# A change to a kernel

A Trainium2 kernel in Tile for eight cores. Each change is traced through the code before it is run; then its result is given, and at the end why.

## The inputs

From the reference program:

~~~python
kernel_name = 'mk_adj_resnorm_d4_adj_r2_82d9f9'
~~~

The reference program's inputs, by name, type and shape, before any split over the cores:

~~~text
x: bfloat16 [4096, 64]
adj: bfloat16 [4096, 4096]
L0_gnn_weight: bfloat16 [64, 64]
L0_gnn_bias: bfloat16 [64]
L1_gnn_W1: bfloat16 [64, 64]
L1_gnn_wih1: bfloat16 [192, 64]
L1_gnn_whh1: bfloat16 [192, 64]
L1_gnn_bih1: bfloat16 [192]
L1_gnn_bhh1: bfloat16 [192]
L1_gnn_W2: bfloat16 [64, 64]
L1_gnn_wih2: bfloat16 [192, 64]
L1_gnn_whh2: bfloat16 [192, 64]
L1_gnn_bih2: bfloat16 [192]
L1_gnn_bhh2: bfloat16 [192]
L2_gnn_W: bfloat16 [64, 64]
L3_gnn_W: bfloat16 [64, 128]
~~~

## The kernel

This version passes the check below.

~~~python
import ml_dtypes
import numpy as np
import concourse.bass as bass
import concourse.tile as tile
from concourse import mybir
DT = mybir.dt
ALU = mybir.AluOpType
AF = mybir.ActivationFunctionType
AX = mybir.AxisListType
ET = mybir.EngineType
NB = 8
CUT = 100.0
EPS = 1e-5
def input_shard_spec():
    return {"adj": (("core_a", "core_b", "hbm"), None)}
def kernel(tc, ins, outs):
    nc = tc.nc
    bf, f32, i16 = DT.bfloat16, DT.float32, DT.int16
    x, adj = ins["x"], ins["adj"]
    out = outs[0]
    pe = nc.tensor
    eye = np.eye(128, dtype=np.float32)
    tri = np.zeros((128, 128), dtype=np.float32)
    for p in range(128):
        tri[p, :p] = -128.0
    cen = np.kron(np.eye(2), np.eye(64) - 1.0 / 64.0).astype(np.float32)
    sel = np.zeros((128, 512), dtype=np.float32)
    for row, slot in ((0, 0), (1, 1), (2, 2), (3, 0), (4, 1), (5, 3)):
        sel[row, 128 * slot : 128 * slot + 128] = 1.0
    consts_np = np.concatenate(
        [eye, tri, np.full((128, 128), -128.0, np.float32), -128.0 * eye, cen, sel], axis=1
    ).astype(ml_dtypes.bfloat16)
    consts_d = nc.inline_tensor(consts_np, name="consts_np")
    with (
        tc.sbuf_pool(name="big", bufs=1) as big,
        tc.sbuf_pool(name="l0", bufs=5) as l0,
        tc.sbuf_pool(name="l0g", bufs=8) as l0g,
        tc.sbuf_pool(name="lw", bufs=2) as lw,
        tc.psum_pool(name="ps", bufs=1) as psp,
    ):
        banks = [psp.tile([128, 512], f32, name=f"bank{i}") for i in range(8)]
        consts = big.tile([128, 1152], bf, name="consts")
        ident = consts[:, 0:128]
        triw = consts[:, 128:256]
        onesw = consts[:, 256:384]
        m128 = consts[:, 384:512]
        cenw = consts[:, 512:640]
        selw = consts[:, 640:1152]
        nc.scalar.preload_act_table(AF.Abs_reciprocal_sqrt)
        xall = big.tile([128, NB, 256], bf, name="xall")
        adjr = [big.tile([128, 4, 512], bf, name=f"adjr{a}") for a in range(NB)]
        adjv = adj[:, :].rearrange("(p q) c -> p q c", q=4)
        sync_order = tc.manual_schedule(engines={ET.SP})
        sync_order.__enter__()
        nc.sync.dma_start(out=consts[:, 0:512], in_=consts_d[:, 0:512])
        def load_adj(a):
            nc.sync.dma_start(out=adjr[a][:], in_=adjv[:, :, 512 * a : 512 * a + 512])
        load_adj(7)
        load_adj(6)
        nc.sync.dma_start(out=consts[:, 512:1152], in_=consts_d[:, 512:1152])
        nc.sync.dma_start(out=xall[:], in_=x[:, :].rearrange("(a p t) f -> p a (t f)", a=NB, p=128))
        load_adj(5)
        xown = big.tile([128, 4, 64], bf, name="xown")
        pid = nc.gpsimd.partition_id()
        nc.gpsimd.dma_start(
            out=xown[:], in_=x[bass.ds(pid * 512, 512), :].rearrange("(p t) f -> p t f", t=4)
        )
        zt = big.tile([128, 512], bf, name="zt")
        nc.vector.memset(zt[:], 0.0)
        ones64 = big.tile([128, 64], bf, name="ones64")
        nc.vector.memset(ones64[:], 1.0)
        epst = big.tile([128, 1], f32, name="epst")
        nc.vector.memset(epst[:], EPS)
        gath = [[big.tile([128, NB, 128], bf, name=f"gath{k}{c}") for c in range(2)] for k in range(5)]
        adjT = [big.tile([128, 4, 512], bf, name=f"adjT{a}") for a in range(NB)]
        def bd_load(name, n, src):
            t = big.tile([128, n, 128], bf, name=name)
            nc.gpsimd.memset(t[:], 0.0)
            for h in range(2):
                s = slice(64 * h, 64 * h + 64)
                nc.sync.dma_start(out=t[s, :, s], in_=src)
            return t
        one = lambda w: w[:, :].unsqueeze(1)
        w0 = bd_load("w0", 1, one(ins["L0_gnn_weight"]))
        w2 = bd_load("w2", 1, one(ins["L2_gnn_W"]))
        load_adj(4)
        w3 = bd_load("w3", 2, ins["L3_gnn_W"][:, :].rearrange("o (s f) -> o s f", s=2))
        b0 = big.tile([128, 1], f32, name="b0")
        b0r = big.tile([128, 1], bf, name="b0r")
        for h in range(2):
            nc.sync.dma_start(
                out=b0r[64 * h : 64 * h + 64, :], in_=ins["L0_gnn_bias"][:].rearrange("(f o) -> f o", o=1)
            )
        nc.gpsimd.tensor_copy(b0[:], b0r[:])
        load_adj(3)
        gru_in = []
        for k in (1, 2):
            wih = bd_load(f"wih{k}", 3, ins[f"L1_gnn_wih{k}"][:, :].rearrange("(g o) f -> o g f", g=3))
            whh = bd_load(f"whh{k}", 3, ins[f"L1_gnn_whh{k}"][:, :].rearrange("(g o) f -> o g f", g=3))
            load_adj(4 - 2 * k)
            wd = bd_load(f"W{k}", 1, one(ins[f"L1_gnn_W{k}"]))
            bt = big.tile([128, 2, 64], bf, name=f"bt{k}")
            nc.gpsimd.memset(bt[:], 0.0)
            for i, nm in ((0, "bih"), (3, "bhh")):
                for h in range(2):
                    nc.sync.dma_start(
                        out=bt[i : i + 3, h, :], in_=ins[f"L1_gnn_{nm}{k}"][:].rearrange("(g f) -> g f", g=3)
                    )
            if k == 1:
                load_adj(1)
            gru_in.append((wd, wih, whh, bt))
        sync_order.__exit__(None, None, None)
        def bview(i, n):
            return banks[i][:].bitcast(bf)[:, 0:n]
        def mm(o, lhsT, rhs, start, stop):
            pe.matmul(o, lhsT=lhsT, rhs=rhs, start=start, stop=stop, skip_group_check=True)
        w02T = big.tile([128, 256], bf, name="w02T")
        w02c = big.tile([128, 256], bf, name="w02c")
        w0c, w2c = w02c[:, 0:128], w02c[:, 128:256]
        w3c = big.tile([128, 2, 128], bf, name="w3c")
        gru = []
        prep = []
        def prep_a():
            ps = bview(7, 256)
            pe.transpose(ps[:, 0:128], w0[:, 0, :], ident)
            pe.transpose(ps[:, 128:256], w2[:, 0, :], ident)
            nc.vector.tensor_copy(w02T[:], ps)
        def prep_b():
            ps = banks[7][:, 0:256]
            mm(ps[:, 0:128], w02T[:, 0:128], cenw, True, True)
            mm(ps[:, 128:256], w02T[:, 128:256], cenw, True, True)
            nc.vector.tensor_copy(w02c[:], ps)
        def prep_c():
            ps = banks[7][:, 0:256]
            mm(ps[:, 0:128], w3[:, 0, :], cenw, True, True)
            mm(ps[:, 128:256], w3[:, 1, :], cenw, True, True)
            nc.vector.tensor_tensor(w3c[:, 0, :], ps[:, 0:128], cenw, op=ALU.add)
            nc.vector.tensor_copy(w3c[:, 1, :], ps[:, 128:256])
        prep += [prep_a, prep_b, prep_c]
        for k in range(2):
            wd, wih, whh, bt = gru_in[k]
            wihT = big.tile([128, 384], bf, name=f"wihT{k}")
            wh = big.tile([128, 3, 128], bf, name=f"wh{k}")
            WT = big.tile([128, 128], bf, name=f"WT{k}")
            wi = big.tile([128, 3, 128], bf, name=f"wi{k}")
            gru.append((wi, wh, bt))
            def p1(wih=wih, wihT=wihT):
                ps = bview(7, 384)
                for g in range(3):
                    pe.transpose(ps[:, 128 * g : 128 * g + 128], wih[:, g, :], ident)
                nc.vector.tensor_copy(wihT[:], ps)
            def p2(whh=whh, wh=wh):
                ps = bview(7, 384)
                for g in range(3):
                    pe.transpose(ps[:, 128 * g : 128 * g + 128], whh[:, g, :], ident)
                nc.scalar.copy(wh[:].rearrange("p g o -> p (g o)"), ps)
            def p3(wd=wd, WT=WT):
                ps = bview(7, 128)
                pe.transpose(ps, wd[:, 0, :], ident)
                nc.vector.tensor_copy(WT[:], ps)
            def p4(WT=WT, wihT=wihT, wi=wi):
                ps = banks[7][:, 0:384]
                mm(ps, WT[:], wihT[:], True, True)
                nc.scalar.copy(wi[:].rearrange("p g o -> p (g o)"), ps)
            prep += [p1, p2, p3, p4]
        vl0 = l0.tile([128, 512], bf, name="vl")
        nc.gpsimd.memset(vl0[:], 0.0)
        nc.gpsimd.memset(vl0[0:1, :], -CUT)
        vl = {0: vl0}
        M, S2, V, W, G = {}, {}, {}, {}, {}
        agg0 = banks[5][:, 0:256]
        def tr(k, t):
            a = NB - 1 - k
            i = (2 * k + t // 2) % 3
            if t == 0:
                M[k] = l0.tile([128, 4, 512], bf, name="m")
                S2[k] = l0.tile([128, 2, 512], bf, name="s2")
                V[k] = l0.tile([128, 512], bf, name="v")
                W[k] = l0.tile([128, 4, 512], i16, name="w")
            pt = bview(i, 1024).rearrange("p (t n) -> p t n", t=2)
            for q in range(4):
                o = 256 * (q % 2) + 128 * (q // 2)
                pe.transpose(pt[:, t % 2, o : o + 128], adjr[a][:, q, t::4], ident)
            if t % 2 == 1:
                dst = adjT[a][:, t - 1 : t + 1, :]
                if t == 3 and k % 2 == 0:
                    nc.vector.tensor_copy(dst, pt)
                else:
                    nc.scalar.copy(dst, pt)
        def mask(k, tp):
            a = NB - 1 - k
            m = M[k]
            nc.vector.tensor_scalar(
                m[:, 2 * tp : 2 * tp + 2, :], adjT[a][:, 2 * tp : 2 * tp + 2, :], 0.0, None, op0=ALU.not_equal
            )
            nc.vector.tensor_tensor(S2[k][:, tp, :], m[:, 2 * tp, :], m[:, 2 * tp + 1, :], op=ALU.add)
            if tp == 1:
                eng = nc.vector if k in (0, NB - 1) else nc.gpsimd
                eng.tensor_tensor(V[k][:], S2[k][:, 0, :], S2[k][:, 1, :], op=ALU.add)
                if k < NB - 1:
                    vl[k + 1] = l0.tile([128, 512], bf, name="vl")
                    nc.gpsimd.tensor_tensor(vl[k + 1][:], vl[k][:], V[k][:], op=ALU.add)
        def chain(k, t, bank, base):
            ch = banks[bank][:]
            if base:
                mm(ch, onesw, vl[k][:], True, False)
                mm(ch, triw, V[k][:], False, True)
                if t == 1:
                    mm(ch, m128, S2[k][:, 1, :], False, True)
            else:
                mm(ch, m128, M[k][:, t + 1, :], False, True)
            if t != 0:
                G[k, t] = l0g.tile([128, 512], i16, name="g")
                nc.scalar.activation(G[k, t][:], ch, AF.Relu)
        def gate(k, t, bank):
            if t != 0:
                nc.vector.tensor_tensor(
                    W[k][:, t, :].bitcast(bf), G[k, t][:].bitcast(bf), M[k][:, t, :], op=ALU.mult
                )
            else:
                nc.vector.scalar_tensor_tensor(
                    W[k][:, t, :], banks[bank][:], 0.0, M[k][:, t, :], op0=ALU.max, op1=ALU.mult
                )
        def agg(k):
            a = NB - 1 - k
            for t in reversed(range(4)):
                for h in range(2):
                    mm(
                        agg0[64 * h : 64 * h + 64, :], xall[:, a, 64 * t : 64 * t + 64],
                        W[k][:, t, 256 * h : 256 * h + 256].bitcast(bf),
                        k == 0 and t == 3, k == NB - 1 and t == 0,
                    )
        CH = (3, 4, 6)
        order = {ET.PE, ET.Activation, ET.DVE}
        with tc.manual_schedule(engines=order):
            for _ in range(5):
                mm(banks[7][:], zt[:, 0:128], zt[:], True, True)
            for t in range(4):
                tr(0, t)
            mask(0, 0)
            mask(0, 1)
            for t in range(4):
                tr(1, t)
            mask(1, 0)
            steps = {}
            for k in range(6):
                for i in range(4):
                    steps[4 * k + 3 * i] = [(k, 3 - i, CH[k % 3], i == 0)]
            b6, b7 = (3, 1), (4, 2)
            for u, st in (
                (24, [(6, 3, b6[0], True)]),
                (25, [(6, 1, b6[1], True)]),
                (27, [(6, 2, b6[0], False)]),
                (28, [(6, 0, b6[1], False), (7, 3, b7[0], True)]),
                (29, [(7, 1, b7[1], True)]),
                (30, [(7, 2, b7[0], False)]),
                (31, [(7, 0, b7[1], False)]),
            ):
                steps[u] = steps.get(u, []) + st
            late = {u: [] for u in range(40)}
            for u, st in steps.items():
                for k, t, bank, base in st:
                    late[u + (1 if t == 0 or u >= 24 else 2)].append((k, t, bank))
            aggs = {4 * k + 12: k for k in range(5)} | {31: 5, 32: 6, 33: 7}
            for u in range(34):
                for st in steps.get(u, []):
                    chain(*st)
                for st in late[u]:
                    gate(*st)
                if u in aggs:
                    agg(aggs[u])
                kk, t = u // 4 + 2, u % 4
                if kk < NB:
                    tr(kk, t)
                if t == 0 and kk - 1 < NB:
                    mask(kk - 1, 1)
                if t == 3 and kk < NB:
                    mask(kk, 0)
                if u >= 19 and prep:
                    prep.pop(0)()
        PN, TF, GT, AG = (4, 6), (4, 6), (2, 3), (0, 1)
        DPS = 7
        cs = [slice(0, 128), slice(128, 256)]
        with (
            tc.collective(
                replica_groups=[list(range(8))], shared_outs=[g[:] for gg in gath for g in gg], sems=10
            ) as cc,
            tc.manual_schedule(engines={ET.PE}),
        ):
            pairs = [(a, t) for a in range(NB) for t in range(4)]
            left = list(pairs)
            def fill(n):
                for _ in range(n):
                    if left:
                        a, t = left.pop(0)
                        for h in range(2):
                            mm(
                                banks[DPS][64 * h : 64 * h + 64, 0:256], ones64[:],
                                adjT[a][:, t, 256 * h : 256 * h + 256], (a, t) == (0, 0), not left,
                            )
                    else:
                        mm(banks[5][:, 0:256], zt[:, 0:128], zt[:, 0:256], True, True)
            def pn(c):
                return banks[PN[c]][:, 0:128]
            def tf(c, i=0):
                return banks[TF[c]][:].bitcast(bf)[:, 512 + 128 * i : 640 + 128 * i]
            def gt(c, i):
                return banks[GT[c]][:, 128 * i : 128 * i + 128]
            def ag(c):
                return banks[AG[c]][:, 0:128]
            def to_feat(node, c, dst, i=0, eng=None):
                pe.transpose(tf(c, i), node, ident)
                nc.scalar.copy(dst, tf(c, i))
            def layer_norm(c, outs_):
                ss = lw.tile([128, 2], f32, name=f"ss{c}")
                for h in range(2):
                    sq = lw.tile([128, 64], bf, name=f"sq{c}{h}")
                    v = pn(c)[:, 64 * h : 64 * h + 64]
                    nc.scalar.activation(sq[:], v, AF.Square, accum_out=ss[:, h : h + 1])
                rs = lw.tile([128, 2], f32, name=f"rs{c}")
                nc.scalar.activation(rs[:], ss[:], AF.Abs_reciprocal_sqrt, bias=epst[:], scale=1.0 / 64.0)
                pv = pn(c).rearrange("p (h f) -> p h f", h=2)
                for o, ex in outs_:
                    sc = rs
                    if ex is not None:
                        sc = lw.tile([128, 2], f32, name=f"rse{c}")
                        nc.vector.tensor_tensor(sc[:], rs[:], ex, op=ALU.mult)
                    nc.vector.tensor_tensor(
                        o.rearrange("p (h f) -> p h f", h=2), pv,
                        sc[:].unsqueeze(2).to_broadcast([128, 2, 64]), op=ALU.mult,
                    )
            def send(k, c, payload):
                cc.remote_dma_broadcast_einops(
                    gath[k][c][:], payload, remote_sem=cc.sems[2 * k + c], repeat="R p f -> S p R f"
                )
            def recv(k):
                for c in range(2):
                    cc.wait_inc(cc.sems[2 * k + c], 16, acquire=[gath[k][c][:]])
            def spmm(k, p, c, start, stop, part=range(NB)):
                for a in part:
                    for t in range(2):
                        for h in range(2):
                            mm(
                                ag(c)[64 * h : 64 * h + 64, :], gath[k][p][:, a, 64 * t : 64 * t + 64],
                                adjT[a][:, 2 * p + t, 256 * h + 128 * c : 256 * h + 128 * c + 128],
                                start and (a, t) == (0, 0), stop and (a, t) == (NB - 1, 1),
                            )
            def node(name):
                return big.tile([128, 2, 128], bf, name=name)
            def feat(name):
                return big.tile([128, 256], bf, name=name)
            xoT = feat("xoT")
            xown2 = xown[:].rearrange("p (c h) f -> p c (h f)", c=2)
            for c in range(2):
                pe.transpose(tf(c), xown2[:, c, :], ident)
                nc.vector.tensor_scalar(xoT[:, cs[c]], tf(c), b0[:], None, op0=ALU.add)
            agg0s = feat("agg0s")
            for c in range(2):
                (nc.scalar.mul if c else nc.vector.tensor_scalar_mul)(
                    agg0s[:, cs[c]], agg0[:, cs[c]], float(2.0 ** (127 - CUT))
                )
            x1, x1T = node("x1"), feat("x1T")
            for c in range(2):
                mm(pn(c), xoT[:, cs[c]], cenw, True, False)
                mm(pn(c), agg0s[:, cs[c]], w0c, False, True)
            for c in range(2):
                layer_norm(c, [(x1[:, c, :], None)])
                send(0, c, x1[:, c, :])
            recv(0)
            fill(6)
            for c in range(2):
                to_feat(x1[:, c, :], c, x1T[:, cs[c]])
            def gru_pre(k, c, hT):
                wi, wh, bt = gru[k]
                mm(banks[GT[c]][:], bt[:].rearrange("o h f -> o (h f)"), selw, True, False)
                for i in (0, 1, 3):
                    mm(gt(c, i), wh[:, min(i, 2), :], hT[:, cs[c]], False, i == 3)
            def evac(c):
                ags = lw.tile([128, 128], bf, name=f"ags{c}")
                nc.vector.tensor_copy(ags[:], ag(c))
                return ags
            def gru_post(k, c, hT, ags):
                wi, wh, bt = gru[k]
                for i in (0, 2, 1):
                    mm(gt(c, i), wi[:, i, :], ags[:], False, True)
                r = lw.tile([128, 128], f32, name=f"r{c}")
                nc.scalar.activation(r[:], gt(c, 0), AF.Sigmoid)
                z = lw.tile([128, 128], bf, name=f"z{c}")
                nc.scalar.activation(z[:], gt(c, 1), AF.Sigmoid)
                omz = lw.tile([128, 128], bf, name=f"omz{c}")
                nc.scalar.activation(omz[:], gt(c, 1), AF.Sigmoid, scale=-1.0)
                t1 = lw.tile([128, 128], f32, name=f"t1{c}")
                nc.vector.tensor_tensor(t1[:], r[:], gt(c, 3), op=ALU.mult)
                t2 = lw.tile([128, 128], f32, name=f"t2{c}")
                nc.vector.tensor_tensor(t2[:], t1[:], gt(c, 2), op=ALU.add)
                zx = lw.tile([128, 128], bf, name=f"zx{c}")
                nc.vector.tensor_tensor(zx[:], z[:], hT[:, cs[c]], op=ALU.mult)
                n = lw.tile([128, 128], bf, name=f"n{c}")
                nc.scalar.activation(n[:], t2[:], AF.Tanh)
                t3 = lw.tile([128, 128], bf, name=f"t3{c}")
                nc.vector.tensor_tensor(t3[:], omz[:], n[:], op=ALU.mult)
                return t3, zx
            for c in range(2):
                gru_pre(0, c, x1T)
            fill(4)
            for c in range(2):
                spmm(0, 0, c, True, False)
            spmm(0, 1, 0, False, True)
            ags = evac(0)
            spmm(0, 1, 1, False, False, range(0, 5))
            tz = [gru_post(0, 0, x1T, ags)]
            spmm(0, 1, 1, False, True, range(5, NB))
            tz.append(gru_post(0, 1, x1T, evac(1)))
            fill(4)
            h1, h1T = node("h1"), feat("h1T")
            for c in range(2):
                t3, zx = tz[c]
                mm(pn(c), zx[:], ident, True, False)
                mm(pn(c), t3[:], ident, False, True)
                nc.vector.tensor_scalar(h1[:, c, :], pn(c), 0.0, None, op0=ALU.max)
                send(1, c, h1[:, c, :])
                fill(4)
            recv(1)
            for c in range(2):
                to_feat(h1[:, c, :], c, h1T[:, cs[c]])
            for c in range(2):
                gru_pre(1, c, h1T)
            fill(len(left))
            deg = big.tile([128, 256], f32, name="deg")
            rdeg = big.tile([128, 256], f32, name="rdeg")
            dcl = big.tile([128, 256], f32, name="dcl")
            dsq = big.tile([128, 256], f32, name="dsq")
            dinv = big.tile([128, 256], f32, name="dinv")
            dinvb = big.tile([128, 256], bf, name="dinvb")
            nc.vector.tensor_scalar(deg[:], banks[DPS][:, 0:256], 1.0, None, op0=ALU.add)
            for c in range(2):
                nc.vector.reciprocal(rdeg[:, cs[c]], deg[:, cs[c]])
            nc.vector.tensor_scalar(dcl[:], deg[:], 1e-35, None, op0=ALU.max)
            nc.scalar.activation(dsq[:], dcl[:], AF.Abs_reciprocal_sqrt)
            nc.vector.scalar_tensor_tensor(dinv[:], deg[:], 0.0, dsq[:], op0=ALU.is_gt, op1=ALU.mult)
            nc.vector.tensor_copy(dinvb[:], dinv[:])
            dnode = big.tile([128, 2, 2], f32, name="dnode")
            for c in range(2):
                spmm(1, 0, c, True, False)
            spmm(1, 1, 0, False, True)
            for c in range(2):
                pe.transpose(tf(c, 1), dinvb[:, cs[c]], ident)
                nc.vector.tensor_copy(dnode[:, c, :], tf(c, 1).rearrange("p (h f) -> p h f", h=2)[:, :, 0])
            ags = evac(0)
            spmm(1, 1, 1, False, False, range(0, 5))
            tz = [gru_post(1, 0, h1T, ags)]
            spmm(1, 1, 1, False, True, range(5, NB))
            tz.append(gru_post(1, 1, h1T, evac(1)))
            x2, y2, x2T, y2T = node("x2"), node("y2"), feat("x2T"), feat("y2T")
            for c in range(2):
                mm(pn(c), x1T[:, cs[c]], cenw, True, False)
            fill(4)
            for c in range(2):
                t3, zx = tz[c]
                hp = lw.tile([128, 128], bf, name=f"hp{c}")
                nc.vector.tensor_tensor(hp[:], t3[:], zx[:], op=ALU.add)
                hr = lw.tile([128, 128], bf, name=f"hr{c}")
                nc.vector.tensor_scalar(hr[:], hp[:], 0.0, None, op0=ALU.max)
                mm(pn(c), hr[:], cenw, False, True)
                fill(2)
            for c in range(2):
                layer_norm(c, [(y2[:, c, :], dnode[:, c, :]), (x2[:, c, :], None)])
                send(2, c, y2[:, c, :])
            recv(2)
            fill(4)
            for c in range(2):
                to_feat(y2[:, c, :], c, y2T[:, cs[c]])
                to_feat(x2[:, c, :], c, x2T[:, cs[c]], i=1)
            fill(6)
            def tail(k, scale, w):
                for c in range(2):
                    spmm(k, 0, c, k != 2, False)
                a = [lw.tile([128, 128], bf, name=f"ags{c}") for c in range(2)]
                spmm(k, 1, 0, False, True)
                nc.vector.tensor_tensor(a[0][:], ag(0), scale[:, cs[0]], op=ALU.mult)
                spmm(k, 1, 1, False, False, range(0, 5))
                mm(pn(0), a[0][:], w, False, True)
                spmm(k, 1, 1, False, True, range(5, NB))
                nc.vector.tensor_tensor(a[1][:], ag(1), scale[:, cs[1]], op=ALU.mult)
                fill(2)
                mm(pn(1), a[1][:], w, False, True)
                fill(6)
            for c in range(2):
                mm(ag(c), ident, y2T[:, cs[c]], True, False)
                mm(pn(c), x2T[:, cs[c]], cenw, True, False)
            tail(2, dinv, w2c)
            x3, x3T = node("x3"), feat("x3T")
            for c in range(2):
                layer_norm(c, [(x3[:, c, :], None)])
                send(3, c, x3[:, c, :])
            recv(3)
            for c in range(2):
                to_feat(x3[:, c, :], c, x3T[:, cs[c]])
            for c in range(2):
                mm(pn(c), x3T[:, cs[c]], w3c[:, 0, :], True, False)
            fill(8)
            tail(3, rdeg, w3c[:, 1, :])
            x4 = node("x4")
            for c in range(2):
                layer_norm(c, [(x4[:, c, :], None)])
                send(4, c, x4[:, c, :])
            recv(4)
            outv = out[:, :].rearrange("(a p c h) f -> c p a (h f)", a=NB, p=128, c=2)
            for c in range(2):
                (nc.scalar if c else nc.sync).dma_start(out=outv[c], in_=gath[4][c][:])
~~~

## The check

Each version is built for the chip and then run in the instruction-level simulator with its race detector on. The run must end, and the outputs must be finite and agree with the reference within bounds. A version can fail by a data race, a semaphore race, a deadlock, NaN or inf, wrong values, a read of memory that it has not written, or a refusal by the build. The simulator fills memory that was never written with NaN and refuses most reads of bytes that still belong to an earlier tile. Tile gives a tile its slot at its first write; tiles of one tag take their slots in the order in which the code first writes them, while other ready work may be reordered; a deadlock over slots is found when the kernel is built.

## Change 1, to the kernel above

~~~diff
--- before.py
+++ after.py
@@ -33,8 +33,8 @@
     consts_d = nc.inline_tensor(consts_np, name="consts_np")
     with (
         tc.sbuf_pool(name="big", bufs=1) as big,
-        tc.sbuf_pool(name="l0", bufs=5) as l0,
-        tc.sbuf_pool(name="l0g", bufs=8) as l0g,
+        tc.sbuf_pool(name="l0", bufs=4) as l0,
+        tc.sbuf_pool(name="l0m", bufs=5) as l0m,
         tc.sbuf_pool(name="lw", bufs=2) as lw,
         tc.psum_pool(name="ps", bufs=1) as psp,
     ):
@@ -52,12 +52,15 @@
         adjv = adj[:, :].rearrange("(p q) c -> p q c", q=4)
         sync_order = tc.manual_schedule(engines={ET.SP})
         sync_order.__enter__()
-        nc.sync.dma_start(out=consts[:, 0:512], in_=consts_d[:, 0:512])
+        nc.sync.dma_start(out=consts[:, 0:128], in_=consts_d[:, 0:128])
         def load_adj(a):
             nc.sync.dma_start(out=adjr[a][:], in_=adjv[:, :, 512 * a : 512 * a + 512])
-        load_adj(7)
+        for i in range(2):
+            nc.sync.dma_start(
+                out=adjr[7][:, 2 * i : 2 * i + 2, :], in_=adjv[:, 2 * i : 2 * i + 2, 3584:4096]
+            )
+        nc.sync.dma_start(out=consts[:, 128:1152], in_=consts_d[:, 128:1152])
         load_adj(6)
-        nc.sync.dma_start(out=consts[:, 512:1152], in_=consts_d[:, 512:1152])
         nc.sync.dma_start(out=xall[:], in_=x[:, :].rearrange("(a p t) f -> p a (t f)", a=NB, p=128))
         load_adj(5)
         xown = big.tile([128, 4, 64], bf, name="xown")
@@ -71,7 +74,9 @@
         nc.vector.memset(ones64[:], 1.0)
         epst = big.tile([128, 1], f32, name="epst")
         nc.vector.memset(epst[:], EPS)
-        gath = [[big.tile([128, NB, 128], bf, name=f"gath{k}{c}") for c in range(2)] for k in range(5)]
+        gath = [[big.tile([128, NB, 128], bf, name=f"gath{k}{c}")[:] for c in range(2)] for k in range(4)]
+        gout = big.tile([128, NB, 256], bf, name="gout")
+        gath.append([gout[:, :, 128 * c : 128 * c + 128] for c in range(2)])
         adjT = [big.tile([128, 4, 512], bf, name=f"adjT{a}") for a in range(NB)]
         def bd_load(name, n, src):
             t = big.tile([128, n, 128], bf, name=name)
@@ -131,7 +136,7 @@
             mm(ps[:, 128:256], w02T[:, 128:256], cenw, True, True)
             nc.vector.tensor_copy(w02c[:], ps)
         def prep_c():
-            ps = banks[7][:, 0:256]
+            ps = banks[5][:, 0:256]
             mm(ps[:, 0:128], w3[:, 0, :], cenw, True, True)
             mm(ps[:, 128:256], w3[:, 1, :], cenw, True, True)
             nc.vector.tensor_tensor(w3c[:, 0, :], ps[:, 0:128], cenw, op=ALU.add)
@@ -145,21 +150,21 @@
             wi = big.tile([128, 3, 128], bf, name=f"wi{k}")
             gru.append((wi, wh, bt))
             def p1(wih=wih, wihT=wihT):
-                ps = bview(7, 384)
+                ps = bview(5, 384)
                 for g in range(3):
                     pe.transpose(ps[:, 128 * g : 128 * g + 128], wih[:, g, :], ident)
                 nc.vector.tensor_copy(wihT[:], ps)
             def p2(whh=whh, wh=wh):
-                ps = bview(7, 384)
+                ps = bview(5, 384)
                 for g in range(3):
                     pe.transpose(ps[:, 128 * g : 128 * g + 128], whh[:, g, :], ident)
                 nc.scalar.copy(wh[:].rearrange("p g o -> p (g o)"), ps)
             def p3(wd=wd, WT=WT):
-                ps = bview(7, 128)
+                ps = bview(5, 128)
                 pe.transpose(ps, wd[:, 0, :], ident)
                 nc.vector.tensor_copy(WT[:], ps)
             def p4(WT=WT, wihT=wihT, wi=wi):
-                ps = banks[7][:, 0:384]
+                ps = banks[5][:, 0:384]
                 mm(ps, WT[:], wihT[:], True, True)
                 nc.scalar.copy(wi[:].rearrange("p g o -> p (g o)"), ps)
             prep += [p1, p2, p3, p4]
@@ -168,38 +173,40 @@
         nc.gpsimd.memset(vl0[0:1, :], -CUT)
         vl = {0: vl0}
         M, S2, V, W, G = {}, {}, {}, {}, {}
+        pts = {}
         agg0 = banks[5][:, 0:256]
         def tr(k, t):
             a = NB - 1 - k
             i = (2 * k + t // 2) % 3
             if t == 0:
-                M[k] = l0.tile([128, 4, 512], bf, name="m")
+                M[k] = l0m.tile([128, 4, 512], bf, name="m")
                 S2[k] = l0.tile([128, 2, 512], bf, name="s2")
                 V[k] = l0.tile([128, 512], bf, name="v")
                 W[k] = l0.tile([128, 4, 512], i16, name="w")
+                G[k] = l0.tile([128, 4, 512], i16, name="g")
             pt = bview(i, 1024).rearrange("p (t n) -> p t n", t=2)
             for q in range(4):
                 o = 256 * (q % 2) + 128 * (q // 2)
                 pe.transpose(pt[:, t % 2, o : o + 128], adjr[a][:, q, t::4], ident)
             if t % 2 == 1:
                 dst = adjT[a][:, t - 1 : t + 1, :]
-                if t == 3 and k % 2 == 0:
+                if k == 0:
+                    nc.vector.tensor_scalar(M[k][:, t - 1 : t + 1, :], pt, 0.0, None, op0=ALU.not_equal)
+                    nc.scalar.copy(dst, pt)
+                elif t == 3:
                     nc.vector.tensor_copy(dst, pt)
                 else:
                     nc.scalar.copy(dst, pt)
-        def mask(k, tp):
-            a = NB - 1 - k
+        def mask(k):
+            nc.vector.tensor_scalar(M[k][:], adjT[NB - 1 - k][:], 0.0, None, op0=ALU.not_equal)
+        def sums(k):
             m = M[k]
-            nc.vector.tensor_scalar(
-                m[:, 2 * tp : 2 * tp + 2, :], adjT[a][:, 2 * tp : 2 * tp + 2, :], 0.0, None, op0=ALU.not_equal
-            )
-            nc.vector.tensor_tensor(S2[k][:, tp, :], m[:, 2 * tp, :], m[:, 2 * tp + 1, :], op=ALU.add)
-            if tp == 1:
-                eng = nc.vector if k in (0, NB - 1) else nc.gpsimd
-                eng.tensor_tensor(V[k][:], S2[k][:, 0, :], S2[k][:, 1, :], op=ALU.add)
-                if k < NB - 1:
-                    vl[k + 1] = l0.tile([128, 512], bf, name="vl")
-                    nc.gpsimd.tensor_tensor(vl[k + 1][:], vl[k][:], V[k][:], op=ALU.add)
+            nc.vector.tensor_tensor(S2[k][:], m[:, 0::2, :], m[:, 1::2, :], op=ALU.add)
+            eng = nc.vector if k in (0, NB - 1) else nc.gpsimd
+            eng.tensor_tensor(V[k][:], S2[k][:, 0, :], S2[k][:, 1, :], op=ALU.add)
+            if k < NB - 1:
+                vl[k + 1] = l0.tile([128, 512], bf, name="vl")
+                nc.gpsimd.tensor_tensor(vl[k + 1][:], vl[k][:], V[k][:], op=ALU.add)
         def chain(k, t, bank, base):
             ch = banks[bank][:]
             if base:
@@ -209,18 +216,12 @@
                     mm(ch, m128, S2[k][:, 1, :], False, True)
             else:
                 mm(ch, m128, M[k][:, t + 1, :], False, True)
-            if t != 0:
-                G[k, t] = l0g.tile([128, 512], i16, name="g")
-                nc.scalar.activation(G[k, t][:], ch, AF.Relu)
-        def gate(k, t, bank):
-            if t != 0:
-                nc.vector.tensor_tensor(
-                    W[k][:, t, :].bitcast(bf), G[k, t][:].bitcast(bf), M[k][:, t, :], op=ALU.mult
-                )
-            else:
-                nc.vector.scalar_tensor_tensor(
-                    W[k][:, t, :], banks[bank][:], 0.0, M[k][:, t, :], op0=ALU.max, op1=ALU.mult
-                )
+            nc.scalar.activation(G[k][:, t, :], ch, AF.Relu)
+        def gate(k, p):
+            sl = slice(2 * p, 2 * p + 2)
+            nc.vector.tensor_tensor(
+                W[k][:, sl, :].bitcast(bf), G[k][:, sl, :].bitcast(bf), M[k][:, sl, :], op=ALU.mult
+            )
         def agg(k):
             a = NB - 1 - k
             for t in reversed(range(4)):
@@ -233,57 +234,65 @@
         CH = (3, 4, 6)
         order = {ET.PE, ET.Activation, ET.DVE}
         with tc.manual_schedule(engines=order):
-            for _ in range(5):
+            for _ in range(7):
                 mm(banks[7][:], zt[:, 0:128], zt[:], True, True)
             for t in range(4):
                 tr(0, t)
-            mask(0, 0)
-            mask(0, 1)
+            sums(0)
             for t in range(4):
                 tr(1, t)
-            mask(1, 0)
-            steps = {}
+            steps = {u: [] for u in range(36)}
+            gates = {u: [] for u in range(36)}
             for k in range(6):
                 for i in range(4):
-                    steps[4 * k + 3 * i] = [(k, 3 - i, CH[k % 3], i == 0)]
-            b6, b7 = (3, 1), (4, 2)
+                    steps[4 * k + 1 + 3 * i].append((k, 3 - i, CH[k % 3], i == 0))
+                gates[4 * k + 9].append((k, 1))
+                gates[4 * k + 12].append((k, 0))
             for u, st in (
-                (24, [(6, 3, b6[0], True)]),
-                (25, [(6, 1, b6[1], True)]),
-                (27, [(6, 2, b6[0], False)]),
-                (28, [(6, 0, b6[1], False), (7, 3, b7[0], True)]),
-                (29, [(7, 1, b7[1], True)]),
-                (30, [(7, 2, b7[0], False)]),
-                (31, [(7, 0, b7[1], False)]),
+                (25, (6, 3, 3, True)),
+                (27, (6, 2, 3, False)),
+                (29, (7, 3, 4, True)),
+                (29, (6, 1, 3, False)),
+                (30, (7, 1, 2, True)),
+                (31, (6, 0, 3, False)),
+                (32, (7, 2, 4, False)),
+                (33, (7, 0, 2, False)),
             ):
-                steps[u] = steps.get(u, []) + st
-            late = {u: [] for u in range(40)}
-            for u, st in steps.items():
-                for k, t, bank, base in st:
-                    late[u + (1 if t == 0 or u >= 24 else 2)].append((k, t, bank))
-            aggs = {4 * k + 12: k for k in range(5)} | {31: 5, 32: 6, 33: 7}
-            for u in range(34):
-                for st in steps.get(u, []):
+                steps[u].append(st)
+            gates[28].append((6, 1))
+            gates[32].append((6, 0))
+            gates[33].append((7, 1))
+            gates[34].append((7, 0))
+            aggs = {4 * k + 14: k for k in range(5)} | {32: 5, 33: 6, 35: 7}
+            for u in range(36):
+                kk, t = u // 4 + 2, u % 4
+                for st in steps[u]:
                     chain(*st)
-                for st in late[u]:
-                    gate(*st)
                 if u in aggs:
                     agg(aggs[u])
-                kk, t = u // 4 + 2, u % 4
                 if kk < NB:
                     tr(kk, t)
-                if t == 0 and kk - 1 < NB:
-                    mask(kk - 1, 1)
-                if t == 3 and kk < NB:
-                    mask(kk, 0)
-                if u >= 19 and prep:
+                mk = kk - 1
+                if t == 0 and mk == 7:
+                    mask(mk)
+                if t in (0, 1):
+                    for g in gates[u]:
+                        gate(*g)
+                if t == 0 and mk < 7:
+                    mask(mk)
+                if t == 1 and mk < NB:
+                    sums(mk)
+                if t in (2, 3):
+                    for g in gates[u]:
+                        gate(*g)
+                if u >= 26 and u % 2 == 0 and len(prep) > 9:
                     prep.pop(0)()
         PN, TF, GT, AG = (4, 6), (4, 6), (2, 3), (0, 1)
         DPS = 7
         cs = [slice(0, 128), slice(128, 256)]
         with (
             tc.collective(
-                replica_groups=[list(range(8))], shared_outs=[g[:] for gg in gath for g in gg], sems=10
+                replica_groups=[list(range(8))], shared_outs=[g for gg in gath[:4] for g in gg] + [gout[:]], sems=10
             ) as cc,
             tc.manual_schedule(engines={ET.PE}),
         ):
@@ -331,11 +340,11 @@
                     )
             def send(k, c, payload):
                 cc.remote_dma_broadcast_einops(
-                    gath[k][c][:], payload, remote_sem=cc.sems[2 * k + c], repeat="R p f -> S p R f"
+                    gath[k][c], payload, remote_sem=cc.sems[2 * k + c], repeat="R p f -> S p R f"
                 )
             def recv(k):
                 for c in range(2):
-                    cc.wait_inc(cc.sems[2 * k + c], 16, acquire=[gath[k][c][:]])
+                    cc.wait_inc(cc.sems[2 * k + c], 16, acquire=[gath[k][c]])
             def spmm(k, p, c, start, stop, part=range(NB)):
                 for a in part:
                     for t in range(2):
@@ -370,6 +379,10 @@
             fill(6)
             for c in range(2):
                 to_feat(x1[:, c, :], c, x1T[:, cs[c]])
+            prep_c, p1, p2, p3, p4, r1, r2, r3, r4 = prep
+            p2()
+            p1()
+            p3()
             def gru_pre(k, c, hT):
                 wi, wh, bt = gru[k]
                 mm(banks[GT[c]][:], bt[:].rearrange("o h f -> o (h f)"), selw, True, False)
@@ -402,7 +415,8 @@
                 return t3, zx
             for c in range(2):
                 gru_pre(0, c, x1T)
-            fill(4)
+            p4()
+            fill(2)
             for c in range(2):
                 spmm(0, 0, c, True, False)
             spmm(0, 1, 0, False, True)
@@ -411,7 +425,9 @@
             tz = [gru_post(0, 0, x1T, ags)]
             spmm(0, 1, 1, False, True, range(5, NB))
             tz.append(gru_post(0, 1, x1T, evac(1)))
-            fill(4)
+            r1()
+            r2()
+            fill(3)
             h1, h1T = node("h1"), feat("h1T")
             for c in range(2):
                 t3, zx = tz[c]
@@ -419,8 +435,11 @@
                 mm(pn(c), t3[:], ident, False, True)
                 nc.vector.tensor_scalar(h1[:, c, :], pn(c), 0.0, None, op0=ALU.max)
                 send(1, c, h1[:, c, :])
-                fill(4)
+                fill(3)
             recv(1)
+            r3()
+            r4()
+            prep_c()
             for c in range(2):
                 to_feat(h1[:, c, :], c, h1T[:, cs[c]])
             for c in range(2):
@@ -505,6 +524,4 @@
                 layer_norm(c, [(x4[:, c, :], None)])
                 send(4, c, x4[:, c, :])
             recv(4)
-            outv = out[:, :].rearrange("(a p c h) f -> c p a (h f)", a=NB, p=128, c=2)
-            for c in range(2):
-                (nc.scalar if c else nc.sync).dma_start(out=outv[c], in_=gath[4][c][:])
+            nc.sync.dma_start(out=out[:, :].rearrange("(a p t) f -> p a (t f)", a=NB, p=128), in_=gout[:])
~~~

### Trace

1. Hunks in order.
 - Pools: `l0` goes from 5 to 4 buffers, `l0g` is removed, and `l0m` (5) is new.
 - Loads: consts is split at column 128, `adjr[7]` is loaded in two q halves, and adj 6 comes later.
 - `gath`: round 4 becomes two column views of `gout`.
 - Prep: `prep_c` and p1 to p4 move from bank 7 to bank 5.
 - `tr`: M from `l0m`, one `G[k]` tile of four t, and for k=0 the mask is taken from PSUM.
 - `mask` and `sums` are split; `chain` always evacuates by Relu; `gate` takes a pair p.
 - Schedule: 7 warm matmuls, new `steps`, `gates` and `aggs` tables, and a new order inside the u loop.
 - Collective: shared_outs, send and recv use the views; the remaining prep runs between rounds; there is one output DMA.

2. Space. Before: `l0` is 5 × (vl 1024 + m 4096 + s2 2048 + v 1024 + w 4096) = 61440, plus g 8 × 1024, giving 69632 bytes. After: 4 × (1024 + 2048 + 1024 + 4096 + 4096) = 49152, plus m 5 × 4096 = 20480, giving 69632. `gath` is 8 × 2048 + 4096, equal to 10 × 2048. No growth.

3. Loads. `3584:4096` is 512·7 onward, and q pairs 0:2 and 2:4 cover `adjr[7]`. `ident` needs columns 0:128 only; `triw`, `onesw` and `m128` arrive in the second DMA, and the dependency on that write orders the chain matmuls. All 1152 columns are written.

4. `tr` for k=0. For t=1 the DVE writes `M[0][:, 0:2, :]` from `pt` and ACT copies the same bank 0 to adjT. Could the two reads collide? The Trainium skill (PSUM) says that ACT and DVE reads on one bank do collide if simultaneous, but Tile serializes same-bank pairs of two engines within a tensor. The operand is a bf16 PSUM read with an SBUF output, which is legal.

5. `sums`. `m[:, 0::2]` is m0, m2 and `m[:, 1::2]` is m1, m3, so S2 slot 0 is m0+m1 and slot 1 is m2+m3, as before. Timing: mask(k) is at u=4(k-1), after tr(k) at u=4(k-2) to 4(k-2)+3; sums(k) is at u=4k-3; the chain base for k is at 4k+1. For k=7: mask at 24, sums at 25, chain at 29. For k=0, M comes from `tr` and sums(0) precedes the loop. These orders hold.

6. Slot reuse. M[5] is first written at u=16, when M[0] was last read by gate(0,0) at u=12. M[7] is written at 24 and M[2] ends at 20. G[4] is written at 17 and G[0] ends at 12; G[7] at 29 and G[3] ends at 24. W[4] is first written at 25 and agg(0) is at 14; W[7] at 33 and agg(3) at 26. vl[7] is written at 21 and vl[3] was read at 13. No in-order queue waits on something behind itself here.

7. PSUM chain banks. Bank 3 holds k=3 until u=22, then k=6 from 25. Bank 4 holds k=4 until 26, then k=7 from 29. Bank 6 holds k=5 until 30. Bank 2 last serves tr(7, 0..1) at u=20 and 21, then `(7, 1, 2, True)` at 30. Each base matmul has start True over a freed bank. For k=6 the single chain 3, 2, 1, 0 on bank 3 adds M3, M2, M1 in turn, which gives the right prefix; for k=7 t=1 starts with its own base plus `S2[:, 1]`.

8. Gates against chains. For k=0: t=3 at u=1, t=2 at 4, gate(0,1) at 9; t=1 at 7, t=0 at 10, gate(0,0) at 12. For k=6: chains 25, 27, 29, 31 and gates 28, 32. For k=7: chains 29, 32, 30, 33 and gates 33, 34. G is written before every gate.

9. Aggs against gates. Question: does each `agg(k)` come after both gates of its block? The body emits `chain`, then `if u in aggs: agg(aggs[u])`, then `tr`, and only then the gates under `t in (0, 1)` or `t in (2, 3)`. So a gate at the same u as its agg is traced later.
 - k=0: gates 9, 12; agg 14.
 - k=4: gates 25, 28; agg 30.
 - k=5: `gates[4 * k + 12]` is gates[32], holding (5, 0) before (6, 0) is appended; the agg table has `32: 5`.
 - k=6: gates 28, 32; agg 33.
 - k=7: gates 33, 34; agg 35.
 At u=32, `agg(5)` is traced before `gate(5, 0)`.

10. Contents at that read. `agg(5)` loops t=3, 2, 1, 0 with rhs `W[5][:, t, ...]`. Only gate(5, 1) at u=29 has run, writing slice 2:4. The only writer of `W[5][:, 0:2, :]` is gate(5, 0), traced after. In the old loop the gates preceded `agg`; the new order takes that away for the one block with equal u. Can a dependency rescue it? Tile builds RAW from access history in program order, so the earlier read gets no edge from the later write; instead the later write gets a WAR edge and waits. PE and DVE are both manually ordered, so no reordering helps. W has 4 slots, and W[5] takes a slot that W[1] or another earlier W tile held, so slices 0:2 still hold that tile's bytes. The simulator refuses this read.

11. Remaining places. Prep has 11 entries; pops at u=26 and 28 leave 9, matching the nine names. Bank 5 work follows the `agg0s` reads of `agg0`, and p4 precedes gru_post(0). r1 to r4 precede gru_post(1), and `prep_c` precedes the w3c use.

12. Output. Row t = 2c+h and column (c, h, f) of `gout` agree with `(a p t) f -> p a (t f)`. Both halves are acquired by `recv(4)` before the DMA.

13. Weighing. The slots, banks and output layout close. The `agg(5)` read of `W[5]` slices 0 and 1 before their only write occurs on every schedule, and it precedes any value comparison. The forecast is a refused read of bytes belonging to another tile; wrong values or NaN would come only if that read were let through.

Verdict before the run: it reads memory that it has not written, or goes out of bounds (chance of passing: 3 in 100).

### Result

The version read memory that it had not written, or went out of bounds.

~~~text
concourse.bass_interp.WorkerFailure: Worker process crashed during simulation: 1 (exit code 1), 2 (exit code 1), 3 (exit code 1), 4 (exit code 1), 5 (exit code 1), 6 (exit code 1), 7 (exit code 1), 8 (exit code 1)
Worker 1 raised RuntimeError: Attempt to read data for sbuf tensor w_407 (id: 94) accessed memory that's potentially conflicting with
- w_301 (line 185, id: 76)
(The other workers' errors are in this exception's `raised`, and on stderr.)
~~~

## Trying a fix

Steps 9 and 10 found this fault: `w_407` is likely `W[5]`, read by `agg(5)` at u=32 ahead of `gate(5, 0)`, and `w_301` an earlier tile of tag `w` in that slot. The repair must trace `agg(5)` after u=32 and keep one block per key of `aggs`.

~~~diff
--- before.py
+++ after.py
@@ -264,5 +264,5 @@
             gates[33].append((7, 1))
             gates[34].append((7, 0))
-            aggs = {4 * k + 14: k for k in range(5)} | {32: 5, 33: 6, 35: 7}
+            aggs = {4 * k + 14: k for k in range(5)} | {33: 5, 34: 6, 35: 7}
             for u in range(36):
                 kk, t = u // 4 + 2, u % 4
~~~

With `agg(5)` at u=33 and `agg(6)` at u=34, both follow `gate(5, 0)` and `gate(6, 0)` of u=32; `agg(7)` at u=35 follows u=34. The start and stop blocks stay first and last. No space changes, and no `W` tile first written later waits for blocks 5 or 6. The remaining risk is a fault hidden so far, chiefly in the strided `gout` views of round 4 or the prep moved to bank 5. Chance of passing: 88 in 100.

The patched version passed the check.

The run confirms that the read before the write is gone and that the `gout` views and the bank 5 prep pass together; no hunk was tested alone, and nothing ran on a chip. The patch cures the order and gives up one trip for `agg(5)` and `agg(6)`. "must trace `agg(5)` after u=32" is too strong: with chain (5, 0) at u=30, moving gate (5, 0) to u=31 would also serve.

## Why change 1 failed

The deciding rule is the check's: it refuses most reads of bytes that still belong to an earlier tile, `agg(5)`'s read of `W[5]` among them. The order comes from the code, and Tile builds no read-after-write edge from a write traced after the read.

A chip would be harmed (not run): by the code, TensorE would add products of block 5's features with stale gate values of an earlier block into `agg0`. In the original kernel the gates stood before `agg` in the body, which would have protected a shared trip, and its tables held none.

The trace in hindsight. Step 9 decided it, by setting gate (5, 0) and `agg(5)` on the same trip and reading which comes first in the body; step 10 drew the refused read, and both hold. The run's message bears out step 13, which expected a refused read and not a value error. The patched version keeps the slot, bank, prep and output lines that steps 2 to 8, 11 and 12 closed, and its pass in the simulator agrees with them.

To carry over. When a software-pipelined loop is reordered so that a consumer stands before its producer in the body, compare the trip tables entry by entry, hand-written tail entries included. With the consumer first in the body, the trip that writes a slice must come before the trip that reads it; on a shared or later trip the write is traced after the read.
